# Attention evacuation order and PE slot positions rearranged; final layer-norm shift moved from GPSIMD to VectorE

A Trainium2 kernel in raw Bass, reviewed for correctness before it was run.

## The reference

~~~python
import numpy as np
import jax
import jax.numpy as jnp
def _softmax(x, axis=-1):
    return jax.nn.softmax(x, axis=axis)
def _gelu(x):
    return jax.nn.gelu(x, approximate=True)
def _silu(x):
    return jax.nn.silu(x)
def _sigmoid(x):
    return jax.nn.sigmoid(x)
def _layernorm(x, axis=-1, eps=1e-05):
    m = jnp.mean(x, axis=axis, keepdims=True)
    v = jnp.var(x, axis=axis, keepdims=True)
    return (x - m) / jnp.sqrt(v + eps)
def _scatter_add(tgt, idx, src, axis=0):
    return tgt.at[idx].add(src)
def _segment_sum(src, seg, n):
    return jax.ops.segment_sum(src, seg, n)
kernel_name = 'mk_seq_postln_d1_jaxref_r8_b83ff8'
def setup_inputs(seed: int=0):
    np.random.seed(seed)
    _w = jnp.asarray
    def _L0_attn_setup():
        import jax, jax.numpy as jnp
        import numpy as np
        HIDDEN = 128
        HEADS = 16
        HEAD_DIM = HIDDEN // HEADS
        B, S = (4, 256)
        key = jax.random.key(seed)
        ks = jax.random.split(key, 10)
        scale = 1.0 / np.sqrt(HIDDEN)
        def lin(k):
            return jax.random.uniform(k, (HIDDEN, HIDDEN), jnp.float32, -scale, scale)
        return {'x': jax.random.normal(ks[0], (B, S, HIDDEN), jnp.float32), 'Wq': lin(ks[1]), 'bq': jnp.zeros((HIDDEN,), jnp.float32), 'Wk': lin(ks[2]), 'bk': jnp.zeros((HIDDEN,), jnp.float32), 'Wv': lin(ks[3]), 'bv': jnp.zeros((HIDDEN,), jnp.float32), 'Wo': lin(ks[4]), 'bo': jnp.zeros((HIDDEN,), jnp.float32), 'head_mask': jnp.ones((HEADS,), jnp.float32)}
    _L0_attn_in = _L0_attn_setup()
    def _L0_ffn_setup():
        import jax, jax.numpy as jnp
        import numpy as np
        import math
        N_EMBD = 128
        HIDDEN = 4 * N_EMBD
        N_EXPERTS = 8
        TOP_K = 2
        B, T = (4, 256)
        def new_gelu(x):
            c = math.sqrt(2.0 / math.pi)
            return 0.5 * x * (1.0 + jnp.tanh(c * (x + 0.044715 * x * x * x)))
        def _moe_forward(x, Wfc_s, bfc_s, Wproj_s, bproj_s, Wr, Wfc, bfc, Wproj, bproj):
            Bb, Tt, C = x.shape
            xf = x.reshape(Bb * Tt, C)
            N = Bb * Tt
            shared = new_gelu(xf @ Wfc_s + bfc_s) @ Wproj_s + bproj_s
            logits = xf @ Wr
            probs = jax.nn.softmax(logits, axis=-1)
            topk_p, topk_i = jax.lax.top_k(probs, TOP_K)
            topk_p = topk_p / jnp.sum(topk_p, axis=-1, keepdims=True)
            gate = jnp.zeros((N, N_EXPERTS), dtype=xf.dtype)
            gate = gate.at[jnp.arange(N)[:, None], topk_i].add(topk_p)
            routed = jnp.zeros_like(xf)
            for e in range(N_EXPERTS):
                h = new_gelu(xf @ Wfc[e] + bfc[e]) @ Wproj[e] + bproj[e]
                routed = routed + h * gate[:, e:e + 1]
            return (shared + routed).reshape(Bb, Tt, C)
        key = jax.random.key(seed)
        ks = jax.random.split(key, 10)
        s = 0.02
        return {'x': jax.random.normal(ks[0], (B, T, N_EMBD), dtype=jnp.float32), 'Wfc_s': jax.random.normal(ks[1], (N_EMBD, HIDDEN), dtype=jnp.float32) * s, 'bfc_s': jnp.zeros((HIDDEN,), dtype=jnp.float32), 'Wproj_s': jax.random.normal(ks[2], (HIDDEN, N_EMBD), dtype=jnp.float32) * s, 'bproj_s': jnp.zeros((N_EMBD,), dtype=jnp.float32), 'Wr': jax.random.normal(ks[3], (N_EMBD, N_EXPERTS), dtype=jnp.float32) * s, 'Wfc': jax.random.normal(ks[4], (N_EXPERTS, N_EMBD, HIDDEN), dtype=jnp.float32) * s, 'bfc': jnp.zeros((N_EXPERTS, HIDDEN), dtype=jnp.float32), 'Wproj': jax.random.normal(ks[5], (N_EXPERTS, HIDDEN, N_EMBD), dtype=jnp.float32) * s, 'bproj': jnp.zeros((N_EXPERTS, N_EMBD), dtype=jnp.float32)}
    _L0_ffn_in = _L0_ffn_setup()
    _d = {'L0_attn_x': _L0_attn_in['x'], 'L0_attn_Wq': _L0_attn_in['Wq'], 'L0_attn_bq': _L0_attn_in['bq'], 'L0_attn_Wk': _L0_attn_in['Wk'], 'L0_attn_bk': _L0_attn_in['bk'], 'L0_attn_Wv': _L0_attn_in['Wv'], 'L0_attn_bv': _L0_attn_in['bv'], 'L0_attn_Wo': _L0_attn_in['Wo'], 'L0_attn_bo': _L0_attn_in['bo'], 'L0_attn_head_mask': _L0_attn_in['head_mask'], 'L0_ffn_Wfc_s': _L0_ffn_in['Wfc_s'], 'L0_ffn_bfc_s': _L0_ffn_in['bfc_s'], 'L0_ffn_Wproj_s': _L0_ffn_in['Wproj_s'], 'L0_ffn_bproj_s': _L0_ffn_in['bproj_s'], 'L0_ffn_Wr': _L0_ffn_in['Wr'], 'L0_ffn_Wfc': _L0_ffn_in['Wfc'], 'L0_ffn_bfc': _L0_ffn_in['bfc'], 'L0_ffn_Wproj': _L0_ffn_in['Wproj'], 'L0_ffn_bproj': _L0_ffn_in['bproj']}
    _x0 = _d['L0_attn_x']
    _d['L0_attn_x'] = jax.random.normal(jax.random.fold_in(jax.random.key(seed), 1), (16, 256, 128), dtype=_x0.dtype)
    del _x0
    return _d
def reference(L0_attn_x, L0_attn_Wq, L0_attn_bq, L0_attn_Wk, L0_attn_bk, L0_attn_Wv, L0_attn_bv, L0_attn_Wo, L0_attn_bo, L0_attn_head_mask, L0_ffn_Wfc_s, L0_ffn_bfc_s, L0_ffn_Wproj_s, L0_ffn_bproj_s, L0_ffn_Wr, L0_ffn_Wfc, L0_ffn_bfc, L0_ffn_Wproj, L0_ffn_bproj):
    def _L0_attn_ref(x, Wq, bq, Wk, bk, Wv, bv, Wo, bo, head_mask):
        import jax, jax.numpy as jnp
        import numpy as np
        HIDDEN = 128
        HEADS = 16
        HEAD_DIM = HIDDEN // HEADS
        B, S = (4, 256)
        b, s, _ = x.shape
        q = (x @ Wq.T + bq).reshape(b, s, HEADS, HEAD_DIM)
        k = (x @ Wk.T + bk).reshape(b, s, HEADS, HEAD_DIM)
        v = (x @ Wv.T + bv).reshape(b, s, HEADS, HEAD_DIM)
        attn = jnp.einsum('bqhd,bkhd->bhqk', q, k) / np.sqrt(HEAD_DIM).astype(np.float32)
        attn = jax.nn.softmax(attn, axis=-1)
        attn = attn * head_mask[None, :, None, None]
        out = jnp.einsum('bhqk,bkhd->bqhd', attn, v).reshape(b, s, HIDDEN)
        return out @ Wo.T + bo
    def _L0_ffn_ref(x, Wfc_s, bfc_s, Wproj_s, bproj_s, Wr, Wfc, bfc, Wproj, bproj):
        import jax, jax.numpy as jnp
        import numpy as np
        import math
        N_EMBD = 128
        HIDDEN = 4 * N_EMBD
        N_EXPERTS = 8
        TOP_K = 2
        B, T = (4, 256)
        def new_gelu(x):
            c = math.sqrt(2.0 / math.pi)
            return 0.5 * x * (1.0 + jnp.tanh(c * (x + 0.044715 * x * x * x)))
        def _moe_forward(x, Wfc_s, bfc_s, Wproj_s, bproj_s, Wr, Wfc, bfc, Wproj, bproj):
            Bb, Tt, C = x.shape
            xf = x.reshape(Bb * Tt, C)
            N = Bb * Tt
            shared = new_gelu(xf @ Wfc_s + bfc_s) @ Wproj_s + bproj_s
            logits = xf @ Wr
            probs = jax.nn.softmax(logits, axis=-1)
            topk_p, topk_i = jax.lax.top_k(probs, TOP_K)
            topk_p = topk_p / jnp.sum(topk_p, axis=-1, keepdims=True)
            gate = jnp.zeros((N, N_EXPERTS), dtype=xf.dtype)
            gate = gate.at[jnp.arange(N)[:, None], topk_i].add(topk_p)
            routed = jnp.zeros_like(xf)
            for e in range(N_EXPERTS):
                h = new_gelu(xf @ Wfc[e] + bfc[e]) @ Wproj[e] + bproj[e]
                routed = routed + h * gate[:, e:e + 1]
            return (shared + routed).reshape(Bb, Tt, C)
        return _moe_forward(x, Wfc_s, bfc_s, Wproj_s, bproj_s, Wr, Wfc, bfc, Wproj, bproj)
    x = L0_attn_x
    x = _layernorm(x + _L0_attn_ref(x, L0_attn_Wq, L0_attn_bq, L0_attn_Wk, L0_attn_bk, L0_attn_Wv, L0_attn_bv, L0_attn_Wo, L0_attn_bo, L0_attn_head_mask), axis=-1)
    x = _layernorm(x + _L0_ffn_ref(x, L0_ffn_Wfc_s, L0_ffn_bfc_s, L0_ffn_Wproj_s, L0_ffn_bproj_s, L0_ffn_Wr, L0_ffn_Wfc, L0_ffn_bfc, L0_ffn_Wproj, L0_ffn_bproj), axis=-1)
    return x
_drawn_inputs = setup_inputs
def setup_inputs(seed=0):
    import zlib
    import numpy as np
    out = dict(_drawn_inputs(seed))
    spreads = {'L0_attn_bq': (0.0, 0.8),
     'L0_attn_bk': (0.0, 0.8),
     'L0_attn_bv': (0.0, 0.1),
     'L0_attn_bo': (0.0, 0.1),
     'L0_ffn_bfc_s': (0.0, 0.314),
     'L0_ffn_bproj_s': (0.0, 0.1),
     'L0_ffn_bfc': (0.0, 0.485),
     'L0_ffn_bproj': (0.0, 0.1)}
    factors = {'L0_attn_Wq': 3.991, 'L0_attn_Wk': 3.917}
    for name, (base, spread) in spreads.items():
        noise = np.random.default_rng([zlib.crc32(name.encode()), seed]).standard_normal(out[name].shape)
        drawn = base * np.exp(spread * noise) if base else spread * noise
        out[name] = jnp.asarray(drawn.astype(out[name].dtype))
    for name, factor in factors.items():
        out[name] = (out[name] * factor).astype(out[name].dtype)
    return out
~~~

## The kernel before

This version passed the check below.

Parts that the change does not touch are left out, as marked.

~~~python
from contextlib import ExitStack
import concourse.bass as bass
from concourse import mybir
F32 = mybir.dt.float32
BF16 = mybir.dt.bfloat16
ACT = mybir.ActivationFunctionType
ALU = mybir.AluOpType
AX_X = mybir.AxisListType.X
P = 128
D = 128
HEADS = 16
DH = D // HEADS
BATCHES = 16
SEQ = 256
TOKENS = BATCHES * SEQ
TILES = SEQ // P
HALF = HEADS // 2
PAIRS = HEADS // 2
QUADS = HEADS // 4
EPS = 1e-5
SCORE_SCALE = float(DH) ** -0.5
ROW_MAX = 6 * DH
FIRST_LOOP, LOOPS = 2, 5
PASSED = [None]
# ... lines 25 to 46 left out
def build_attention(nc, a):
    ctx = ExitStack()
    with ctx:
        def sb(name, shape, dt=F32):
            return ctx.enter_context(nc.sbuf_tensor(name, shape, dt))
        def ps(name, shape, dt=F32):
            return ctx.enter_context(nc.psum_tensor(name, shape, dt))
        def sem(name):
            return ctx.enter_context(nc.semaphore(name))
        q_rows = nc.dram_tensor("q_rows", [2, ROW_MAX + 3, HEADS, SEQ], BF16, kind="Internal").ap()
        k_rows = nc.dram_tensor("k_rows", [2, ROW_MAX, HEADS, SEQ], BF16, kind="Internal").ap()
# ... lines 58 to 143 left out
        def _(sp):
            for tile, name in ((wq, "wq_t"), (wk, "wk_t"), (bq, "bq"), (bk, "bk"), (wv, "wv_t"), (wo, "wo_t"),
                               (bv, "bv")):
                sp.dma_start(tile[:], a[name]).then_inc(weights_in, 16)
            sp.dma_start(mask_col[:], a["mask"].unsqueeze(1).to_broadcast([HEADS, DH])).then_inc(weights_in, 16)
            def load_xt(b):
                sp.dma_start(x_t[:, b.par], a["x_t"][:, bass.ds(b.n * SEQ, SEQ)]).then_inc(xt_in[b.par], 16)
# ... lines 151 to 155 left out
            for par in range(2):
                sp.dma_start(q_rows[par, ROW_MAX:ROW_MAX + 3], zero_rows[:].unsqueeze(1).to_broadcast([3, HEADS, SEQ])).then_inc(zeros_out, 16)
                sp.dma_start(k_stack[ROW_MAX:ROW_MAX + 3, par], one_rows[:].unsqueeze(1).to_broadcast([3, HEADS, SEQ])).then_inc(zeros_out, 16)
            sp.wait_ge(zeros_out, 64)
            def load_max(b, half):
# ... lines 161 to 172 left out
            def step(u, c):
# ... lines 174 to 177 left out
                if b.exists():
                    if b.since(2):
                        sp.wait_ge(v_projected, b.n - 1)
                    load_xt(b)
                b = Batch(u, c, 2)
# ... lines 183 to 217 left out
        def _(pool):
# ... lines 219 to 229 left out
            def split_max(b, half):
# ... lines 231 to 233 left out
                done = (2 * b.n + half) * 4
                wait_first(pool, max_done, HEADS * b.n + (half + 1) * HALF)
                if b.since(1):
                    wait_first(pool, max_turned, 2 * b.n + half - 1)
                nc.gpsimd.tensor_scalar(parts[:, 0], largest, 1.0, 1.0, ALU.mult, ALU.mult).then_inc(max_split, 1)
                pool.wait_ge(max_split, done + 1)
                nc.gpsimd.tensor_tensor(rest, largest, parts[:, 0], ALU.subtract).then_inc(max_split, 1)
                wait_first(pool, max_split, done + 2)
                nc.gpsimd.tensor_scalar(parts[:, 1], rest, 1.0, 1.0, ALU.mult, ALU.mult).then_inc(max_split, 1)
                pool.wait_ge(max_split, done + 3)
                nc.gpsimd.tensor_tensor(parts[:, 2], rest, parts[:, 1], ALU.subtract).then_inc(max_split, 1)
            def split_qk(b):
                parts = qk_parts[:, b.par]
                wait_first(pool, qk_evacuated, 2 * b.n + 2)
                if b.since(2):
                    wait_first(pool, rows_out[b.par], 144 * b.half)
                nc.gpsimd.tensor_scalar(parts[:, :, 0], qk[:], 1.0, 1.0, ALU.mult, ALU.mult).then_inc(qk_split, 1)
                pool.wait_ge(qk_split, 4 * b.n + 1)
                nc.gpsimd.tensor_tensor(qk_rest[:], qk[:], parts[:, :, 0], ALU.subtract).then_inc(qk_split, 1)
                wait_first(pool, qk_split, 4 * b.n + 2)
                nc.gpsimd.tensor_scalar(parts[:, :, 1], qk_rest[:], 1.0, 1.0, ALU.mult, ALU.mult).then_inc(qk_split, 1)
                pool.wait_ge(qk_split, 4 * b.n + 3)
                nc.gpsimd.tensor_tensor(parts[:, :, 2], qk_rest[:], parts[:, :, 1], ALU.subtract).then_inc(qk_split, 1)
            def step(u, c):
                b = Batch(u, c, 2)
                if b.exists():
                    split_max(b, 1)
                b = Batch(u, c, 0)
                if b.exists():
                    split_qk(b)
                b = Batch(u, c, 3)
                if b.exists():
                    pool.wait_ge(x_loaded[b.par], 16 * (b.half + 1))
                    if b.since(1):
                        pool.wait_ge(y_ready, b.n)
                    else:
                        pool.wait_ge(bias_made, 1)
                    nc.gpsimd.tensor_tensor(xb[:], x_in[:, b.par], out_bias[:].unsqueeze(1).to_broadcast([P, TILES, D]),
                                            ALU.add).then_inc(xb_made, 1)
                b = Batch(u, c, 1)
                if b.exists():
                    split_max(b, 0)
                b = Batch(u, c, 3)
                if b.exists():
                    wait_first(pool, stats_done, 4 * b.n + 4)
# ... lines 279 to 283 left out
                    pool.wait_ge(scale_done, 4 * b.n + 2)
                    nc.gpsimd.tensor_tensor(scaled_mean[:], mean_var[:, :, 0], rstd[:], ALU.mult).then_inc(scale_done, 1)
                    wait_first(pool, scale_done, 4 * b.n + 3)
                    nc.gpsimd.tensor_scalar(shift[:], scaled_mean[:], -1.0, 1.0, ALU.mult, ALU.mult).then_inc(scale_done, 1)
            run_steps(pool, step)
        @block.scalar
        def _(act):
            def exp_pair(b, p):
                act.wait_ge(shifted_ready, PAIRS * b.n + p + 1)
                if b.since(1) or p >= 4:
                    act.wait_ge(quad_done, 4 * b.n + p // 2 - 1)
                nc.scalar.activation(probs[:, p % 4], st_ps[:, p % 2], ACT.Exp, scale=SCORE_SCALE).then_inc(exp_done, 1)
            def evacuate_max(b, half):
                rows = 3 * HALF * TILES
                act.wait_ge(max_turned, 2 * b.n + half + 1)
                if b.since(1):
                    act.wait_ge(max_in[half], 48 * b.n)
                nc.scalar.activation(max_t[:, half], misc16[0:rows, 0:P], ACT.Copy).then_inc(max_evacuated, 1)
            def step(u, c):
                b = Batch(u, c, 0)
                if b.exists():
                    act.wait_ge(qk_projected, b.n + 1)
                    if b.since(1):
                        act.wait_ge(qk_split, 4 * b.n)
                    for side, bias in ((0, bq), (1, bk)):
                        nc.scalar.activation(qk[:, side], misc_ps[:, side * SEQ:(side + 1) * SEQ], ACT.Identity,
                                             bias=bias[:]).then_inc(qk_evacuated, 1)
                now, last = Batch(u, c, 2), Batch(u, c, 3)
                if now.exists():
                    exp_pair(now, 0)
                    evacuate_max(now, 1)
                if last.exists():
                    act.wait_ge(quad_done, 4 * last.n + 4)
                    if last.since(1):
                        act.wait_ge(av_turned, last.n)
                    nc.scalar.activation(av[:], av_ps[:], ACT.Copy).then_inc(av_evacuated, 1)
                b = Batch(u, c, 1)
                if b.exists():
                    act.wait_ge(v_projected, b.n + 1)
                    if b.since(2):
                        act.wait_ge(quad_done, 4 * (b.n - 1))
                    for s in range(2):
                        to = v_aug[:, b.par, :, s * HALF:(s + 1) * HALF, 16 * s:16 * s + DH]
                        of = misc_ps[:, 0:SEQ].rearrange("p (t s h d) -> p t s h d", t=TILES, s=2, d=DH)[:, :, s]
                        nc.scalar.activation(to, of, ACT.Copy).then_inc(v_evacuated, 1)
                if now.exists():
                    exp_pair(now, 1)
                    exp_pair(now, 2)
                if last.exists():
                    act.wait_ge(heads_turned, last.n + 1)
                    if last.since(1):
                        act.wait_ge(y_ready, last.n)
                    nc.scalar.activation(heads_t[:], misc_ps[:, 0:SEQ], ACT.Copy).then_inc(heads_evacuated, 1)
                if now.exists():
                    exp_pair(now, 3)
                    exp_pair(now, 4)
                if b.exists():
                    evacuate_max(b, 0)
                if now.exists():
                    exp_pair(now, 5)
                    exp_pair(now, 6)
                if last.exists():
                    act.wait_ge(scale_done, 4 * last.n + 4)
                    for t in range(TILES):
                        tile = last.n * TILES + t
                        to = x1_all[:, tile] if last.fixed else x1_all[:, bass.ds(tile, 1)].rearrange("p o d -> p (o d)")
                        nc.scalar.activation(to, misc_ps[:, t * D:(t + 1) * D], ACT.Identity,
                                             scale=rstd[:, t:t + 1], bias=shift[:, t:t + 1]).then_inc(x1_made, 1)
                if now.exists():
                    exp_pair(now, 7)
            act.wait_ge(weights_in, 128)
            run_steps(act, step)
        @block.vector
        def _(dve):
            nc.vector.memset(k_stack[:].rearrange("p b h t -> p (b h t)").bitcast(F32), 0.0).then_inc(k_cleared, 1)
            nc.vector.memset(v_aug[:], 0.0).then_inc(bv_made, 1)
            dve.wait_ge(bv_made, 1)
            for s in range(2):
                nc.vector.memset(v_aug[:, :, :, s * HALF:(s + 1) * HALF, 16 * s + DH:16 * s + DH + 1], 1.0).then_inc(bv_made, 1)
            dve.wait_ge(weights_in, 128)
            nc.vector.tensor_tensor(bv_masked[:], bv[:].to_broadcast([D, P]), mask_col[:].to_broadcast([D, P]), ALU.mult)\
              .then_inc(bv_made, 1)
            dve.wait_ge(bias_ps, 1)
            dve.wait_ge(bcast_in, 32)
            nc.vector.tensor_tensor(out_bias[:], misc_ps[:, 0:D], bo_row[:], ALU.add).then_inc(bias_made, 1)
            def maxima(b, heads):
                for h in heads:
                    dve.wait_ge(scores_ready, HEADS * b.n + h + 1)
                    if h % HALF == 0 and b.since(1):
                        dve.wait_ge(max_split, (2 * b.n + h // HALF - 1) * 4)
                    nc.vector.tensor_reduce(row_max[:, h], s1_ps[:, h % 2], AX_X, ALU.max, negate=True).then_inc(max_done, 1)
            def step(u, c):
                now, last = Batch(u, c, 1), Batch(u, c, 3)
                if now.exists():
                    maxima(now, range(5))
                if last.exists():
                    blocks = misc_ps[:].rearrange("p (n r) -> p n r", r=16)
                    dve.wait_ge(av_turned, last.n + 1)
                    if last.since(1):
                        dve.wait_ge(heads_turned, last.n)
                    nc.vector.reciprocal(sum_inv[:].unsqueeze(2), blocks[:, :, DH:DH + 1]).then_inc(normalised, 1)
                    dve.wait_ge(normalised, 3 * last.n + 1)
                    nc.vector.tensor_tensor(sum_scale[:].rearrange("p (t h) -> p t h", t=TILES),
                                            sum_inv[:].rearrange("p (t h) -> p t h", t=TILES),
                                            mask_row[:].unsqueeze(1).to_broadcast([P, TILES, HEADS]), ALU.mult)\
                      .then_inc(normalised, 1)
                    dve.wait_ge(normalised, 3 * last.n + 2)
                    nc.vector.tensor_tensor(heads_out[:].rearrange("p t (h d) -> p (t h) d", d=DH), blocks[:, :, 0:DH],
                                            sum_scale[:].unsqueeze(2).to_broadcast([P, 2 * HEADS, DH]), ALU.mult)\
                      .then_inc(normalised, 1)
# ... lines 394 to 408 left out
        def _(pe):
# ... lines 410 to 412 left out
            def scores(b, h):
                if h % HALF == 0:
                    pe.wait_ge(stacks_in[b.par][h // HALF], 32 * (b.half + 1))
                if b.since(1) or h >= 2:
                    pe.wait_ge(max_done, HEADS * b.n + h - 1)
# ... lines 418 to 421 left out
            def shifted_scores(b, h):
                p = h // 2
                if h % HALF == 0:
                    pe.wait_ge(max_in[h // HALF], 48 * (b.n + 1))
                if h % 2 == 0 and (b.since(1) or p >= 2):
                    pe.wait_ge(exp_done, PAIRS * b.n + p - 1)
                for t in range(TILES):
# ... lines 429 to 432 left out
            def quad(b, g):
# ... lines 434 to 439 left out
                for t in range(TILES):
                    for j in range(4):
                        mm = nc.tensor.matmul(av_ps[32 * j:32 * j + 32, r], v_aug[:, b.par, t, s * HALF + r * 4 + j],
                                              probs[:, (2 * g + j // 2) % 4, j % 2, t], start=(s == 0 and t == 0),
                                              stop=(s == 1 and t == 1))
                mm.then_inc(quad_done, 1)
            def turn_max(b, half):
                rows = 3 * HALF * TILES
                wait_first(pe, max_split, (2 * b.n + half) * 4 + 4)
                nc.tensor.transpose(misc16[0:rows, 0:P], max_parts[:, half].rearrange("p r n -> p (r n)"), ident16[:])\
                  .then_inc(max_turned, 1)
            def step(u, c):
                new, now, late, last = (Batch(u, c, back) for back in range(4))
                for slot in range(HEADS):
                    if slot == 0 and new.exists():
                        pe.wait_ge(xt_in[new.par], 16 * (new.half + 1))
                        if last.exists():
                            pe.wait_ge(x1_made, 2 * last.n)
                        if late.exists():
                            pe.wait_ge(max_evacuated, 2 * late.n + 1)
                        elif now.exists():
                            pe.wait_ge(qk_evacuated, 2 * new.n)
                        else:
                            pe.wait_ge(bias_made, 1)
                        nc.tensor.matmul(misc_ps[:, 0:SEQ], wq[:], x_t[:, new.par], start=True, stop=True)
                        nc.tensor.matmul(misc_ps[:, SEQ:2 * SEQ], wk[:], x_t[:, new.par], start=True, stop=True)\
                          .then_inc(qk_projected, 1)
                    if slot == 1 and late.exists():
                        if new.exists():
                            pe.wait_ge(qk_evacuated, 2 * new.n + 2)
                        else:
                            pe.wait_ge(max_evacuated, 2 * late.n + 1)
                            if last.exists():
                                pe.wait_ge(x1_made, 2 * last.n)
                        turn_max(late, 1)
                    if slot == 2 and last.exists():
                        quad(last, 3)
                    if slot == 3 and now.exists():
                        if late.exists():
                            pe.wait_ge(max_evacuated, 2 * late.n + 2)
                        elif new.exists():
                            pe.wait_ge(qk_evacuated, 2 * new.n + 2)
                        for t in range(TILES):
                            mm = nc.tensor.matmul(misc_ps[:, t * D:(t + 1) * D], x_t[:, now.par, t * P:(t + 1) * P], wv[:],
                                                  start=True, stop=True)
                        mm.then_inc(v_projected, 1)
                    if slot == 5 and last.exists():
                        if now.exists():
                            pe.wait_ge(v_evacuated, 2 * now.n + 2)
                        elif late.exists():
                            pe.wait_ge(max_evacuated, 2 * late.n + 2)
                        else:
                            pe.wait_ge(x1_made, 2 * last.n)
                        pe.wait_ge(av_evacuated, last.n + 1)
                        for t in range(TILES):
                            for r in range(2):
                                mm = nc.tensor.transpose(misc_ps[:, (t * 2 + r) * P:(t * 2 + r + 1) * P],
                                                         av[:, r, t * P:(t + 1) * P], ident[:])
                        mm.then_inc(av_turned, 1)
                    if slot == 8 and last.exists():
                        pe.wait_ge(normalised, 3 * last.n + 3)
                        for t in range(TILES):
                            mm = nc.tensor.transpose(misc_ps[:, t * P:(t + 1) * P], heads_out[:, t], ident[:])
                        mm.then_inc(heads_turned, 1)
                    if slot == 10 and now.exists():
                        if last.exists():
                            pe.wait_ge(heads_evacuated, last.n + 1)
                        else:
                            pe.wait_ge(v_evacuated, 2 * now.n + 2)
                        turn_max(now, 0)
                    if slot == 12 and last.exists():
                        pe.wait_ge(heads_evacuated, last.n + 1)
                        if now.exists():
                            pe.wait_ge(max_evacuated, 2 * now.n + 1)
                        pe.wait_ge(xb_made, last.n + 1)
                        for t in range(TILES):
                            nc.tensor.matmul(misc_ps[:, t * D:(t + 1) * D], heads_t[:, t * P:(t + 1) * P], wo[:],
                                             start=True, stop=False)
                            mm = nc.tensor.matmul(misc_ps[:, t * D:(t + 1) * D], ident[:], xb[:, t], start=False, stop=True)
                        mm.then_inc(y_ready, 1)
                    if now.exists():
                        scores(now, slot)
                    if late.exists():
                        shifted_scores(late, slot)
                        if slot in (6, 10, 14):
                            quad(late, (slot - 6) // 4)
            pe.wait_ge(consts_made, 7)
            run_steps(pe, step)
# ... lines 528 to 530 left out
EXPERTS = 8
SHARED = EXPERTS
ALL = EXPERTS + 1
HIDDEN = 512
CHUNKS = HIDDEN // P
FC, PROJ = 0, HIDDEN
BOTH = HIDDEN + CHUNKS * D
TOP = 2
TOKEN_TILES = TOKENS // P
GROUP = 4
GROUPS = TOKEN_TILES // GROUP
EARLY_PLACED = 3
EMPTY_TILES = 12
BLOCK = 2 * P
SLOT_BLOCKS = TOP * TOKENS // BLOCK + EXPERTS - 1
SLOT_TILES = 2 * SLOT_BLOCKS
ROW = D + 2
ROW16 = 2 * ROW
TABLE_LEN = -(-(SLOT_BLOCKS + 4) // 4) * 4
GATE, DEST = D, D + 1
NOWHERE = 1 << 20
X_UNIT = 64.0
W_UNIT = 2048.0
UNIT = X_UNIT * W_UNIT
FAR_BELOW = -3.0e38
# ... lines 556 to 573 left out
def make_moe_buffers(nc, a, ctx):
    def sb(name, shape, dt=F32):
        return ctx.enter_context(nc.sbuf_tensor(name, shape, dt))
# ... lines 577 to 580 left out
    a["slots"] = nc.dram_tensor("slots", [SLOT_TILES * P, ROW], F32, kind="Internal").ap()
    a["results"] = nc.dram_tensor("results", [TOP * TOKENS, D], F32, kind="Internal").ap()
    a["moe_weights_in"] = ctx.enter_context(nc.semaphore("moe_weights_in"))
    a["empty_made"] = ctx.enter_context(nc.semaphore("empty_made"))
    a["rows_placed"] = ctx.enter_context(nc.semaphore("rows_placed"))
    a["slots_emptied"] = ctx.enter_context(nc.semaphore("slots_emptied"))
def load_for_moe(sp, a, u, c):
# ... lines 588 to 590 left out
    def empty(lo, tiles):
        sp.dma_start(a["slots"][lo].rearrange("(s p) r -> p s r", p=P),
                     a["empty_row"][:].unsqueeze(1).to_broadcast([P, tiles, ROW])).then_inc(a["slots_emptied"], 16)
    after = FIRST_LOOP + LOOPS
    if not isinstance(u, int):
# ... lines 596 to 615 left out
def build_moe(nc, a, ctx):
    def sb(name, shape, dt=F32):
        return ctx.enter_context(nc.sbuf_tensor(name, shape, dt))
# ... lines 619 to 664 left out
def route_tokens(nc, a, t):
# ... lines 666 to 670 left out
    with ctx:
        def sb(name, shape, dt=F32):
            return ctx.enter_context(nc.sbuf_tensor(name, shape, dt))
        def ps(name, shape, dt=F32):
            return ctx.enter_context(nc.psum_tensor(name, shape, dt))
        def sem(name):
            return ctx.enter_context(nc.semaphore(name))
        TE = [P, TOKEN_TILES, EXPERTS]
        ET = [P, EXPERTS, TOKEN_TILES]
# ... lines 680 to 719 left out
        QUARTERS = 4
        CUT = TOKEN_TILES // QUARTERS
# ... lines 722 to 742 left out
        def _(sp):
            sp.dma_start(w_r[:], a["w_r"]).then_inc(router_in, 16)
            sp.wait_ge(cleared, 1)
            for row in (0, 32):
                sp.dma_start(b32[row:row + CHUNKS, 0], a["b_fc"].rearrange("e (c m) -> c e m", m=P)).then_inc(biases_in, 16)
                sp.dma_start(b32[row:row + 1, 1], a["b_proj"].unsqueeze(0)).then_inc(biases_in, 16)
            sp.wait_ge(x_low, QUARTERS)
            sp.dma_start(rows2[:, :, 0:D], rows1[:, :, 0:D]).then_inc(rows_copied, 16)
# ... lines 751 to 837 left out
        def _(dve):
            done = [0]
            def then(instruction):
                instruction.then_inc(routed, 1)
                done[0] += 1
                dve.wait_ge(routed, done[0])
            dve.wait_ge(router_split, 1)
            nc.vector.scalar_tensor_tensor(out=wr16[:, 1], in0=w_r[:], scalar=W_UNIT, in1=wr16[:, 0], op0=ALU.mult,
                                           op1=ALU.subtract).then_inc(router_split, 1)
            for q in range(QUARTERS):
                tiles = slice(q * CUT, (q + 1) * CUT)
                dve.wait_ge(x_high, q + 1)
                nc.vector.scalar_tensor_tensor(out=parts1[:, tiles, D:2 * D], in0=x1_all[:, tiles], scalar=X_UNIT,
                                               in1=parts1[:, tiles, 0:D], op0=ALU.mult, op1=ALU.subtract).then_inc(x_low, 1)
            for g in range(1, GROUPS, 2):
                dve.wait_ge(turned, g + 1)
                nc.vector.tensor_copy(x16[:, g * GROUP:(g + 1) * GROUP].rearrange("p t k n -> p (t k n)"), turn16[:, g % 4])\
                  .then_inc(x_turned[1], 1)
            dve.wait_ge(logits_ready, GROUPS)
            dve.wait_ge(routing_consts, 16)
            then(nc.vector.tensor_copy(logits[:], logit_ps[:, 0:TOKEN_TILES * EXPERTS].rearrange("p (t e) -> p t e", e=EXPERTS)))
# ... lines 859 to 896 left out
            TABLE = [1, TABLE_LEN, EXPERTS]
# ... lines 898 to 903 left out
            nc.vector.scalar_tensor_tensor(out=w16[:, 1, SHARED], in0=w32[:, SHARED], scalar=W_UNIT, in1=w16[:, 0, SHARED],
                                           op0=ALU.mult, op1=ALU.subtract).then_inc(weights_low, 1)
            nc.vector.scalar_tensor_tensor(out=b16[32:64], in0=b32[32:64], scalar=W_UNIT, in1=b16[32:64],
                                           op0=ALU.mult, op1=ALU.subtract).then_inc(weights_low, 1)
def shared_expert(nc, a, x1_all, rows1, rows2, w32, w16, b16, pick, x16, slot_at):
    ctx = ExitStack()
    with ctx:
        def sb(name, shape, dt=F32):
            return ctx.enter_context(nc.sbuf_tensor(name, shape, dt))
        def ps(name, shape, dt=F32):
            return ctx.enter_context(nc.psum_tensor(name, shape, dt))
        def sem(name):
            return ctx.enter_context(nc.semaphore(name))
        LAG = 2
        STEPS = TOKEN_TILES + LAG
        COLS = EXPERTS * BOTH // TOKEN_TILES
# ... lines 920 to 968 left out
        def _(dve):
            w32_flat = w32.rearrange("p e c -> p (e c)")
            w_hi, w_lo = (w16[:, part].rearrange("p e c -> p (e c)") for part in range(2))
            def step(u, c):
                t = at(u, c)
                if t.exists():
                    cols = slice(t.n * COLS, (t.n + 1) * COLS) if t.fixed else bass.ds(t.n * COLS, COLS)
                    nc.vector.scalar_tensor_tensor(out=w_lo[:, cols], in0=w32_flat[:, cols], scalar=W_UNIT, in1=w_hi[:, cols],
                                                   op0=ALU.mult, op1=ALU.subtract).then_inc(expert_low, 1)
                    dve.wait_ge(hidden_high, t.n + 1)
                    if t.since(4):
                        dve.wait_ge(projected, t.n - 3)
                    nc.vector.scalar_tensor_tensor(out=hid16[:, t.buf, 1], in0=hid[:, t.buf], scalar=X_UNIT,
                                                   in1=hid16[:, t.buf, 0], op0=ALU.mult, op1=ALU.subtract).then_inc(hidden_low, 1)
                t = at(u, c, LAG)
                if t.exists():
                    rows = slice(t.n, t.n + 1) if t.fixed else bass.ds(t.n, 1)
                    dve.wait_ge(projected, t.n + 1)
                    nc.vector.scalar_tensor_tensor(out=x1_all[:, rows], in0=y_ps[:, t.buf:t.buf + 1, 0:D], scalar=1.0 / UNIT,
                                                   in1=x1_all[:, rows], op0=ALU.mult, op1=ALU.add).then_inc(added, 1)
            run_tiles(dve, step, STEPS, TOKEN_TILES // 4)
def routed_experts(nc, a, w16, b16, pick, ident_h, expert_of):
    ctx = ExitStack()
    with ctx:
        def sb(name, shape, dt=F32):
            return ctx.enter_context(nc.sbuf_tensor(name, shape, dt))
        def ps(name, shape, dt=F32):
            return ctx.enter_context(nc.psum_tensor(name, shape, dt))
        def sem(name):
            return ctx.enter_context(nc.semaphore(name))
        FC_LAG, PROJ_LAG, GATE_LAG = 1, 3, 4
        STEPS = SLOT_BLOCKS + PROJ_LAG
        EARLY = 8
        LOAD = 16
        ALL_LOADED = 16 * -(-(SLOT_TILES - 2 * EARLY) // LOAD)
        LOOP_END = SLOT_BLOCKS // 4
        WIDE = CHUNKS * BLOCK
# ... lines 1006 to 1121 left out
        def _(dve):
            def step(u, c):
# ... lines 1124 to 1131 left out
                if t.exists():
                    tiles = slice(2 * t.n, 2 * t.n + 2) if t.fixed else bass.ds(2 * t.n, 2)
                    if t.since(4):
                        dve.wait_ge(sent[t.buf], 32 * t.turn)
                    nc.vector.tensor_copy(dest[:, t.buf].unsqueeze(2), rows_in[:, tiles, DEST:DEST + 1].bitcast(U32))\
                      .then_inc(dest_made, 1)
                    dve.wait_ge(projected, t.n + 1)
                    nc.vector.tensor_tensor(gated[:, t.buf], y_ps[:, t.buf % 2, 0:2 * D].rearrange("p (k d) -> p k d", d=D),
                                            rows_in[:, tiles, GATE:GATE + 1].to_broadcast([P, 2, D]), ALU.mult)\
                      .then_inc(gated_made, 1)
                t = at(u, c, FC_LAG)
                if t.exists():
# ... lines 1144 to 1146 left out
                    nc.vector.scalar_tensor_tensor(out=hid16[:, t.buf, 1], in0=hid[:, t.buf % 2], scalar=X_UNIT,
                                                   in1=hid16[:, t.buf, 0], op0=ALU.mult, op1=ALU.subtract).then_inc(hidden_low, 1)
            dve.wait_ge(early_loaded, 16)
            for s in range(EARLY):
# ... lines 1151 to 1157 left out
def add_and_normalise(nc, a, x1_all):
    ctx = ExitStack()
    with ctx:
        def sb(name, shape, dt=F32):
            return ctx.enter_context(nc.sbuf_tensor(name, shape, dt))
        def sem(name):
            return ctx.enter_context(nc.semaphore(name))
        first, second = (sb(f"expert{k}", [P, GROUPS, GROUP, D]) for k in range(TOP))
        both = sb("both", [P, 2, GROUP, D])
        total = sb("total", [P, 2, GROUP, D])
        minus_half2 = sb("minus_half2", [P, GROUP])
        stats2 = sb("stats2", [P, GROUP, 6])
        mean_var2 = sb("mean_var2", [P, 2, GROUP, 2])
        var_eps2 = sb("var_eps2", [P, GROUP])
        rstd2 = sb("rstd2", [P, 2, GROUP])
        scaled_mean2 = sb("scaled_mean2", [P, GROUP])
        shift2 = sb("shift2", [P, 2, GROUP])
        results_in = [sem(f"results_in{g}") for g in range(GROUPS)]
        half_made, both_made, totals, scale2_done, normed, out_written = (
            sem("half_made"), sem("both_made"), sem("totals"), sem("scale2_done"), sem("normed"), sem("out_written"))
        DVE_STEPS = 1 + 2 * GROUP
        block = ctx.enter_context(nc.Block())
        @block.sync
        def _(sp):
            for g in range(GROUPS):
                for k, to in enumerate((first, second)):
                    lo = k * TOKENS + g * GROUP * P
                    sp.dma_start(to[:, g], a["results"][lo:lo + GROUP * P].rearrange("(t p) d -> p t d", p=P))\
                      .then_inc(results_in[g], 16)
            for g in range(GROUPS):
                sp.wait_ge(normed, GROUP * (g + 1))
                sp.dma_start(a["out"][g * GROUP * P:(g + 1) * GROUP * P].rearrange("(t p) d -> p t d", p=P), first[:, g])\
                  .then_inc(out_written, 16)
            sp.wait_ge(out_written, 16 * GROUPS)
        @block.gpsimd
        def _(pool):
            nc.gpsimd.memset(minus_half2[:], -0.5).then_inc(half_made, 1)
            pool.wait_ge(half_made, 1)
            def sum_experts(g):
                pool.wait_ge(results_in[g], 32)
                if g >= 2:
                    pool.wait_ge(totals, DVE_STEPS * (g - 2) + 1)
                nc.gpsimd.tensor_tensor(both[:, g % 2], first[:, g], second[:, g], ALU.add).then_inc(both_made, 1)
            sum_experts(0)
            for g in range(GROUPS):
                if g + 1 < GROUPS:
                    sum_experts(g + 1)
                done = 4 * g
                pool.wait_ge(totals, DVE_STEPS * (g + 1))
                if g >= 2:
                    pool.wait_ge(normed, GROUP * (g - 1))
                nc.gpsimd.tensor_scalar(var_eps2[:], mean_var2[:, g % 2, :, 1], EPS, None, ALU.add).then_inc(scale2_done, 1)
                pool.wait_ge(scale2_done, done + 1)
                nc.gpsimd.tensor_tensor(rstd2[:, g % 2], var_eps2[:], minus_half2[:], ALU.pow).then_inc(scale2_done, 1)
                pool.wait_ge(scale2_done, done + 2)
                nc.gpsimd.tensor_tensor(scaled_mean2[:], mean_var2[:, g % 2, :, 0], rstd2[:, g % 2], ALU.mult).then_inc(scale2_done, 1)
                pool.wait_ge(scale2_done, done + 3)
                nc.gpsimd.tensor_scalar(shift2[:, g % 2], scaled_mean2[:], -1.0, 1.0, ALU.mult, ALU.mult).then_inc(scale2_done, 1)
        @block.vector
        def _(dve):
            for g in range(GROUPS):
                dve.wait_ge(both_made, g + 1)
                if g >= 2:
                    dve.wait_ge(normed, GROUP * (g - 1))
                nc.vector.tensor_tensor(total[:, g % 2], x1_all[:, g * GROUP:(g + 1) * GROUP], both[:, g % 2], ALU.add)\
                  .then_inc(totals, 1)
                dve.wait_ge(totals, DVE_STEPS * g + 1)
                for t in range(GROUP):
                    nc.vector.bn_stats(stats2[:, t], total[:, g % 2, t]).then_inc(totals, 1)
                dve.wait_ge(totals, DVE_STEPS * g + 1 + GROUP)
                if g >= 2:
                    dve.wait_ge(scale2_done, 4 * (g - 1))
                for t in range(GROUP):
                    nc.vector.bn_aggr(mean_var2[:, g % 2, t], stats2[:, t]).then_inc(totals, 1)
        @block.scalar
        def _(act):
            for g in range(GROUPS):
                act.wait_ge(scale2_done, 4 * (g + 1))
                for t in range(GROUP):
                    nc.scalar.activation(first[:, g, t], total[:, g % 2, t], ACT.Identity, scale=rstd2[:, g % 2, t:t + 1],
                                         bias=shift2[:, g % 2, t:t + 1]).then_inc(normed, 1)
def build_program(nc, a):
    with ExitStack() as ctx:
        PASSED[0] = ctx.enter_context(nc.semaphore("passed"))
        make_moe_buffers(nc, a, ctx)
        build_attention(nc, a)
        build_moe(nc, a, ctx)
def kernel(L0_attn_x, L0_attn_Wq, L0_attn_bq, L0_attn_Wk, L0_attn_bk, L0_attn_Wv, L0_attn_bv, L0_attn_Wo, L0_attn_bo,
           L0_attn_head_mask, L0_ffn_Wfc_s, L0_ffn_bfc_s, L0_ffn_Wproj_s, L0_ffn_bproj_s, L0_ffn_Wr, L0_ffn_Wfc,
           L0_ffn_bfc, L0_ffn_Wproj, L0_ffn_bproj):
    import numpy as np
    import concourse.bacc as bacc
    from concourse.bass_utils import run_bass_kernel_spmd
    def by_dim(w):
        return np.asarray(w).reshape(HEADS, DH, -1).transpose(1, 0, 2).reshape(D, -1)
    def by_quad(w):
        return np.asarray(w).reshape(2, 2, 4, DH, -1).transpose(1, 0, 2, 3, 4).reshape(D, -1)
    def by_column_tile(w):
        w = np.asarray(w)
# ... lines 1257 to 1283 left out
    for name, array in arrays.items():
        maps[f"in_{name}"] = np.ascontiguousarray(array)
        a[name] = nc.dram_tensor(f"in_{name}", maps[f"in_{name}"].shape, F32, kind="ExternalInput").ap()
    a["out"] = nc.dram_tensor("result", [TOKENS, D], F32, kind="ExternalOutput").ap()
# ... lines 1288 to 1291 left out
~~~

## The change

The attention pipeline is retimed. The last quad of the oldest batch runs one slot earlier, and the transposes, the V projection and the y matmuls that share `misc_ps` each run one slot later. ScalarE interleaves its evacuations with the exponentials in the matching order, so neither engine waits as long on the other.
In the final layer norm, VectorE computes the shift `-mean * rstd` in one `scalar_tensor_tensor`, one group behind its statistics. GPSIMD keeps only the epsilon add and the power, and a new semaphore `shifts_made` releases ScalarE.

~~~diff
--- before.py
+++ after.py
@@ -307,39 +307,39 @@
                         act.wait_ge(qk_split, 4 * b.n)
                     for side, bias in ((0, bq), (1, bk)):
                         nc.scalar.activation(qk[:, side], misc_ps[:, side * SEQ:(side + 1) * SEQ], ACT.Identity,
                                              bias=bias[:]).then_inc(qk_evacuated, 1)
-                now, last = Batch(u, c, 2), Batch(u, c, 3)
+                new, now, last = Batch(u, c, 1), Batch(u, c, 2), Batch(u, c, 3)
                 if now.exists():
                     exp_pair(now, 0)
-                    evacuate_max(now, 1)
                 if last.exists():
                     act.wait_ge(quad_done, 4 * last.n + 4)
                     if last.since(1):
                         act.wait_ge(av_turned, last.n)
                     nc.scalar.activation(av[:], av_ps[:], ACT.Copy).then_inc(av_evacuated, 1)
-                b = Batch(u, c, 1)
-                if b.exists():
-                    act.wait_ge(v_projected, b.n + 1)
-                    if b.since(2):
-                        act.wait_ge(quad_done, 4 * (b.n - 1))
+                if now.exists():
+                    evacuate_max(now, 1)
+                    exp_pair(now, 1)
+                if new.exists():
+                    act.wait_ge(v_projected, new.n + 1)
+                    if new.since(2):
+                        act.wait_ge(quad_done, 4 * (new.n - 1))
                     for s in range(2):
-                        to = v_aug[:, b.par, :, s * HALF:(s + 1) * HALF, 16 * s:16 * s + DH]
+                        to = v_aug[:, new.par, :, s * HALF:(s + 1) * HALF, 16 * s:16 * s + DH]
                         of = misc_ps[:, 0:SEQ].rearrange("p (t s h d) -> p t s h d", t=TILES, s=2, d=DH)[:, :, s]
                         nc.scalar.activation(to, of, ACT.Copy).then_inc(v_evacuated, 1)
                 if now.exists():
-                    exp_pair(now, 1)
                     exp_pair(now, 2)
+                    exp_pair(now, 3)
                 if last.exists():
                     act.wait_ge(heads_turned, last.n + 1)
                     if last.since(1):
                         act.wait_ge(y_ready, last.n)
                     nc.scalar.activation(heads_t[:], misc_ps[:, 0:SEQ], ACT.Copy).then_inc(heads_evacuated, 1)
                 if now.exists():
-                    exp_pair(now, 3)
                     exp_pair(now, 4)
-                if b.exists():
-                    evacuate_max(b, 0)
+                if new.exists():
+                    evacuate_max(new, 0)
                 if now.exists():
                     exp_pair(now, 5)
                     exp_pair(now, 6)
                 if last.exists():
@@ -463,28 +463,28 @@
                             pe.wait_ge(bias_made, 1)
                         nc.tensor.matmul(misc_ps[:, 0:SEQ], wq[:], x_t[:, new.par], start=True, stop=True)
                         nc.tensor.matmul(misc_ps[:, SEQ:2 * SEQ], wk[:], x_t[:, new.par], start=True, stop=True)\
                           .then_inc(qk_projected, 1)
-                    if slot == 1 and late.exists():
+                    if slot == 2 and late.exists():
                         if new.exists():
                             pe.wait_ge(qk_evacuated, 2 * new.n + 2)
                         else:
                             pe.wait_ge(max_evacuated, 2 * late.n + 1)
                             if last.exists():
                                 pe.wait_ge(x1_made, 2 * last.n)
                         turn_max(late, 1)
-                    if slot == 2 and last.exists():
+                    if slot == 1 and last.exists():
                         quad(last, 3)
-                    if slot == 3 and now.exists():
+                    if slot == 4 and now.exists():
                         if late.exists():
                             pe.wait_ge(max_evacuated, 2 * late.n + 2)
                         elif new.exists():
                             pe.wait_ge(qk_evacuated, 2 * new.n + 2)
                         for t in range(TILES):
                             mm = nc.tensor.matmul(misc_ps[:, t * D:(t + 1) * D], x_t[:, now.par, t * P:(t + 1) * P], wv[:],
                                                   start=True, stop=True)
                         mm.then_inc(v_projected, 1)
-                    if slot == 5 and last.exists():
+                    if slot == 6 and last.exists():
                         if now.exists():
                             pe.wait_ge(v_evacuated, 2 * now.n + 2)
                         elif late.exists():
                             pe.wait_ge(max_evacuated, 2 * late.n + 2)
@@ -495,20 +495,20 @@
                             for r in range(2):
                                 mm = nc.tensor.transpose(misc_ps[:, (t * 2 + r) * P:(t * 2 + r + 1) * P],
                                                          av[:, r, t * P:(t + 1) * P], ident[:])
                         mm.then_inc(av_turned, 1)
-                    if slot == 8 and last.exists():
+                    if slot == 9 and last.exists():
                         pe.wait_ge(normalised, 3 * last.n + 3)
                         for t in range(TILES):
                             mm = nc.tensor.transpose(misc_ps[:, t * P:(t + 1) * P], heads_out[:, t], ident[:])
                         mm.then_inc(heads_turned, 1)
-                    if slot == 10 and now.exists():
+                    if slot == 11 and now.exists():
                         if last.exists():
                             pe.wait_ge(heads_evacuated, last.n + 1)
                         else:
                             pe.wait_ge(v_evacuated, 2 * now.n + 2)
                         turn_max(now, 0)
-                    if slot == 12 and last.exists():
+                    if slot == 13 and last.exists():
                         pe.wait_ge(heads_evacuated, last.n + 1)
                         if now.exists():
                             pe.wait_ge(max_evacuated, 2 * now.n + 1)
                         pe.wait_ge(xb_made, last.n + 1)
@@ -1169,11 +1169,11 @@
         stats2 = sb("stats2", [P, GROUP, 6])
         mean_var2 = sb("mean_var2", [P, 2, GROUP, 2])
         var_eps2 = sb("var_eps2", [P, GROUP])
         rstd2 = sb("rstd2", [P, 2, GROUP])
-        scaled_mean2 = sb("scaled_mean2", [P, GROUP])
         shift2 = sb("shift2", [P, 2, GROUP])
         results_in = [sem(f"results_in{g}") for g in range(GROUPS)]
+        shifts_made = sem("shifts_made")
         half_made, both_made, totals, scale2_done, normed, out_written = (
             sem("half_made"), sem("both_made"), sem("totals"), sem("scale2_done"), sem("normed"), sem("out_written"))
         DVE_STEPS = 1 + 2 * GROUP
         block = ctx.enter_context(nc.Block())
@@ -1201,21 +1201,23 @@
             sum_experts(0)
             for g in range(GROUPS):
                 if g + 1 < GROUPS:
                     sum_experts(g + 1)
-                done = 4 * g
+                done = 2 * g
                 pool.wait_ge(totals, DVE_STEPS * (g + 1))
                 if g >= 2:
                     pool.wait_ge(normed, GROUP * (g - 1))
+                    pool.wait_ge(shifts_made, g - 1)
                 nc.gpsimd.tensor_scalar(var_eps2[:], mean_var2[:, g % 2, :, 1], EPS, None, ALU.add).then_inc(scale2_done, 1)
                 pool.wait_ge(scale2_done, done + 1)
                 nc.gpsimd.tensor_tensor(rstd2[:, g % 2], var_eps2[:], minus_half2[:], ALU.pow).then_inc(scale2_done, 1)
-                pool.wait_ge(scale2_done, done + 2)
-                nc.gpsimd.tensor_tensor(scaled_mean2[:], mean_var2[:, g % 2, :, 0], rstd2[:, g % 2], ALU.mult).then_inc(scale2_done, 1)
-                pool.wait_ge(scale2_done, done + 3)
-                nc.gpsimd.tensor_scalar(shift2[:, g % 2], scaled_mean2[:], -1.0, 1.0, ALU.mult, ALU.mult).then_inc(scale2_done, 1)
         @block.vector
         def _(dve):
+            def make_shift(g):
+                dve.wait_ge(scale2_done, 2 * g + 2)
+                nc.vector.scalar_tensor_tensor(out=shift2[:, g % 2].unsqueeze(2), in0=mean_var2[:, g % 2, :, 0:1], scalar=-1.0,
+                                               in1=rstd2[:, g % 2].unsqueeze(2), op0=ALU.mult, op1=ALU.mult)\
+                  .then_inc(shifts_made, 1)
             for g in range(GROUPS):
                 dve.wait_ge(both_made, g + 1)
                 if g >= 2:
                     dve.wait_ge(normed, GROUP * (g - 1))
@@ -1224,16 +1226,17 @@
                 dve.wait_ge(totals, DVE_STEPS * g + 1)
                 for t in range(GROUP):
                     nc.vector.bn_stats(stats2[:, t], total[:, g % 2, t]).then_inc(totals, 1)
                 dve.wait_ge(totals, DVE_STEPS * g + 1 + GROUP)
-                if g >= 2:
-                    dve.wait_ge(scale2_done, 4 * (g - 1))
                 for t in range(GROUP):
                     nc.vector.bn_aggr(mean_var2[:, g % 2, t], stats2[:, t]).then_inc(totals, 1)
+                if g >= 1:
+                    make_shift(g - 1)
+            make_shift(GROUPS - 1)
         @block.scalar
         def _(act):
             for g in range(GROUPS):
-                act.wait_ge(scale2_done, 4 * (g + 1))
+                act.wait_ge(shifts_made, g + 1)
                 for t in range(GROUP):
                     nc.scalar.activation(first[:, g, t], total[:, g % 2, t], ACT.Identity, scale=rstd2[:, g % 2, t:t + 1],
                                          bias=shift2[:, g % 2, t:t + 1]).then_inc(normed, 1)
 def build_program(nc, a):
~~~

## The check

The check is the build for the chip, then a run in the instruction-level simulator with its race detector on. The run must end, and the outputs must be finite and agree with the reference within bounds. The ways it can end:

A. it passes
B. a data race: two accesses to the same memory (SBUF, PSUM or DRAM) that nothing orders, a PSUM bank conflict among them
C. a semaphore race: a wait that different increments can meet, or an increment or clear that is not ordered with a wait and can change what the wait sees
D. deadlock or hang: instructions wait on each other for ever, whether the build finds the cycle, the simulator stops, or the run times out
E. NaN or inf turns up in an output or on the way
F. wrong values: finite, but they differ from the reference by more than the check allows
G. a read of memory that was never written or still holds another tile's data, or an access out of bounds
H. the build refuses the kernel: no space, an operand or instruction that the hardware rules do not allow, or a check of the builder such as low-precision accumulation
I. the chip stops the program with an error

## The review, before the run

**Attention: circular waits.** Name the PE batches N (new), W (now), L (late) and Z (last). ScalarE's new order can be followed against PE slots.
- The qk evacuation needs slot 0. `exp_pair(L,0)` needs slot 1. The `av` evacuation needs `quad(last, 3)`, now also in slot 1.
- `evacuate_max(L,1)` needs `turn_max` in slot 2, which waits for the qk evacuation already done.
- `exp_pair(L,1)` needs slot 3. The V evacuation needs slot 4, which waits for `max_evacuated` 2L+2, already given.
- exp 2 needs slot 5. exp 3 needs slot 7, past slot 6, which asks for `v_evacuated` and `av_evacuated`; both come earlier in ScalarE's order.
- The heads evacuation needs slot 9, exp 4 slot 9, `evacuate_max(W,0)` slot 11, exp 5 slot 11, exp 6 slot 13 and exp 7 slot 15.
- The reverse wait, `exp_done` 8L+p-1 at slot 2p, always names an exponential already issued.

**VectorE against the moved slots.** VectorE does `maxima(now, range(5))`, then waits for `av_turned`. PE reaches slot 6 after `scores(W,5)`, which needs `max_done` 16W+4, so five maxima suffice. `scores(W,7)` needs a sixth, which follows the transposes.

The wait for `y_ready` is in omitted lines. With y in slot 13, `scores(W,12)` needs 16W+11, so at least heads 0 to 10 must precede that wait. A cut at 12, matching the old slot, is fine; a cut at 10 would have worked before and would hang now.

**`misc_ps`.** The order of its uses is unchanged: qk, max half 1, V, av transposes, heads, max half 0, y. Each keeps its wait on the previous reader. `quad(last, 3)` changed places with a user of this bank, and it writes `av_ps`.

**Prologue and epilogue.** Step 1 (W=0, no L), step 2 (no Z), the step with only L=15 and Z=14, and the last step all take branches whose awaited events have already been issued. `max_evacuated` is still incremented in the order 2L+2, then 2W+1.

**`probs`, `v_aug`, `av`.** `quad_done` 4L for exp 2 and 3, and 4(W-1) for V, are both met by slot 1. The transposes' `av_evacuated` wait still precedes `quad(late, 0)` within slot 6.

**Final norm: counts.** `scale2_done` gains 2 per group, and `make_shift(g)` waits for 2g+2. `totals` still gains 9 per group. `shifts_made` gains 1, and ScalarE waits for g+1. No cycle appears: beyond the loads behind `results_in`, Pool's group g-1 needs only bn_aggr(g-1), earlier shifts and `normed`.

**Final norm: buffers.**
- `mean_var2`: `make_shift(g)` reads after bn_aggr(g) → `totals` → Pool → `scale2_done`. bn_aggr(g) overwrites after `make_shift(g-2)`, which had waited for Pool's read; the `normed` wait also implies that shift finished.
- `shift2`: `make_shift(g)` follows a `normed` wait covering ScalarE's group g-2, and the call after the loop is covered by `normed` 24.
- `rstd2`: its two readers from g-2 are covered by `normed` 4(g-1) and `pool.wait_ge(shifts_made, g - 1)`.
- `total` and `stats2`: the waits are unchanged. ScalarE gets `total` and `rstd2` transitively through `shifts_made`.

**Least trusted place: `var_eps2`.** It has one slot. The pow of group g-1 reads it and is now Pool's last scale operation of that group; the epsilon add of group g overwrites it. The old waits at `done + 2` and `done + 3` proved that pow finished. Now `totals` 9(g+1) comes before `make_shift(g-1)`, and `shifts_made` g-1 reaches only pow(g-2).

What remains is Pool program order. Both instructions touch the same partitions, so each Q7 core reads its share before it writes it. The hazard in the Trainium skill's GPSIMD page is a read of partitions written by a different core, which this is not. A detector that demands a semaphore even for a same-engine write after read would report it.

**Shapes and numerics.** All three operands of the new instruction are [128, 4, 1] fp32 on the same partitions. The product is the same up to the place of the sign.

A 0.64, B 0.23, C 0.02, D 0.06, E 0.01, F 0.01, G 0.01, H 0.01, I 0.01

Forecast: A

## The result

The version failed with a data race.

~~~text
RaceCondition: Single-core race (core 0)
WRITE(var_eps2) without proper synchronization with prior op READ(var_eps2) which is Pool instruction #450, but this WRITE is only synchronized with Pool instructions through #449.
Prior Instruction I-7932 :  PL TensorTensor wait:S[scale2_done]>=1 out=[dt.float32@rstd2_set:[[8, 128], [1, 4]]] in=[dt.float32@var_eps2_set:[[4, 128], [1, 4]], dt.float32@minus_half2_set:[[4, 128], [1, 4]]] op=AluOpType.pow  update:S[scale2_done]++1
Current Instruction I-7937 :  PL TensorScalarPtr wait:S[totals]>=18 out=[dt.float32@var_eps2_set:[[4, 128], [1, 4]]] in=[dt.float32@mean_var2_set+9:[[16, 128], [2, 4]], 0.00001] op0=AluOpType.add reverse0=False op1=AluOpType.bypass reverse1=False apply_transpose=False is_tensor_scalar_addr=False is_scalar_tensor_tensor=False is_tensor_tensor_scan=False negate_second_output=False  update:S[scale2_done]++1
~~~

## The repair

A later version passed the same check. Against the failing version:

~~~diff
--- before.py
+++ after.py
@@ -1201,18 +1201,20 @@
             sum_experts(0)
             for g in range(GROUPS):
                 if g + 1 < GROUPS:
                     sum_experts(g + 1)
                 done = 2 * g
                 pool.wait_ge(totals, DVE_STEPS * (g + 1))
                 if g >= 2:
                     pool.wait_ge(normed, GROUP * (g - 1))
                     pool.wait_ge(shifts_made, g - 1)
+                if g >= 1:
+                    pool.wait_ge(scale2_done, done)
                 nc.gpsimd.tensor_scalar(var_eps2[:], mean_var2[:, g % 2, :, 1], EPS, None, ALU.add).then_inc(scale2_done, 1)
                 pool.wait_ge(scale2_done, done + 1)
                 nc.gpsimd.tensor_tensor(rstd2[:, g % 2], var_eps2[:], minus_half2[:], ALU.pow).then_inc(scale2_done, 1)
         @block.vector
         def _(dve):
             def make_shift(g):
                 dve.wait_ge(scale2_done, 2 * g + 2)
                 nc.vector.scalar_tensor_tensor(out=shift2[:, g % 2].unsqueeze(2), in0=mean_var2[:, g % 2, :, 0:1], scalar=-1.0,
                                                in1=rstd2[:, g % 2].unsqueeze(2), op0=ALU.mult, op1=ALU.mult)\
~~~

## Why

**Fault.** `var_eps2` has a single slot. Pool's epsilon add writes it, and Pool's pow reads it. After the change, nothing a semaphore can prove lies between the pow of one group and the epsilon add of the next.

**The trips.** The current instruction waits for `S[totals]>=18`. The code has `pool.wait_ge(totals, DVE_STEPS * (g + 1))` with `DVE_STEPS = 1 + 2 * GROUP` = 9, so this is g = 1. The prior instruction waits for `S[scale2_done]>=1`, which is `done + 1` with `done = 2 * g`, so it is the pow of g = 0.

**What Pool knows at g = 1.**
- Its own wait `pool.wait_ge(scale2_done, done + 1)` at g = 0 proved the epsilon add of group 0. It proved nothing about the pow behind that wait.
- `sum_experts(2)` waits for `results_in[2]` and for `totals` 1. Neither follows the pow.
- `totals` 18 is reached at the last `bn_aggr` of group 1. In VectorE's code, `make_shift(0)`, which waits for `scale2_done` 2, comes after those instructions. So `totals` 18 does not carry the pow.
- The waits on `normed` and `shifts_made` stand under `if g >= 2:`.

This agrees with the message: the pow is Pool #450, and the write is synchronised only through #449. Which instruction #449 is cannot be read off for certain. The code suggests the epsilon add of group 0.

**Later trips.** By count the gap recurs for g = 2 to 7. There `shifts_made` g-1 means `make_shift(g - 2)`, which reaches only the pow of g-2. The run stopped at the first report, so this is not shown by a run.

**Why the earlier version passed.** Two Pool instructions followed the pow, behind `pool.wait_ge(scale2_done, done + 2)` and `pool.wait_ge(scale2_done, done + 3)`. The first of these counted the pow of the same group. Those waits were written for `rstd2` and `scaled_mean2`, but they also protected `var_eps2` for the next group. Moving the shift to VectorE removed them with the instructions they served.

**The repair.** It adds `pool.wait_ge(scale2_done, done)` for `g >= 1`, ahead of the epsilon add. Before trip g exactly 2g increments have been issued, all by Pool: one add and one pow per group. The value 2g can therefore be met only once the pow of g-1 has completed. The wait cannot deadlock, since that pow is earlier in Pool's own code and depends on nothing behind the wait. This is a real order, not a change of what the checker looks at.

**What has nothing to do with it.** The repair is these two lines alone, and the repaired version passed. The rearranged attention slots, ScalarE's new order, `make_shift`, the `shifts_made` counts and ScalarE's new wait are all still in it. The dropped `dve.wait_ge(scale2_done, 4 * (g - 1))` also stayed out.

**Not settled.** Whether the two accesses would ever overlap in time on silicon; no chip run is shown. With a second slot for `var_eps2`, indexed by `g % 2`, the read to clear would be the pow of g-2, which `shifts_made` g-1 reaches from g = 2 on, and at g = 1 the slot has no earlier read; not run.

## On a chip

Probably only the checker objects. The Trainium skill's GPSIMD page says that core k serves the same 16 partitions of every Pool instruction and starts the next one when its own share is finished, and both instructions touch the same elements of `var_eps2`, so each core should have read its share before overwriting it. The page's measured failure is a read of partitions that a different core wrote; this same-core write after read is an inference from the code, with no chip run shown.

## The review in hindsight

The review found the exact place and named it as least trusted. Its arithmetic was right: "`totals` 9(g+1) comes before `make_shift(g-1)`, and `shifts_made` g-1 reaches only pow(g-2)". It also saw that the old `done + 2` and `done + 3` waits had covered the pow. It then chose A, with B at 0.23.

The step that went wrong is "What remains is Pool program order". It answered whether a chip would go wrong, while the check asks whether a semaphore orders the pair. The review even wrote that a detector demanding a semaphore "would report it", and left that open instead of testing it against the code.

The code leaned one way. Another same-engine reuse in the final norm is counted: `dve.wait_ge(totals, DVE_STEPS * g + 1)` makes VectorE wait for its own earlier `bn_aggr` reads before `stats2` is rewritten. In the attention setup, `dve.wait_ge(bv_made, 1)` stands between two VectorE memsets of `v_aug`. Once no wait covered the pow, B was the better letter.

The attention trace was sound; the repaired version passed with that part unchanged.

## What to carry to other kernels

When an instruction moves to another engine, list every buffer that the waits removed with it were protecting, including buffers those waits were not written for. For a single-slot scratch buffer in a loop, check that a semaphore wait or an explicit drain proves the last read of one trip complete before the first write of the next, even when one engine does both. In this run the race detector did not take GPSIMD's program order as that proof, so an argument that the chip is safe does not settle the check.
